# A change to a kernel

A Trainium2 kernel in raw Bass. Each change is traced through the code before it is run; then its result is given, and at the end why.

## The inputs

From the reference program:

~~~python
kernel_name = 'mk_macaron_d1_jaxref_r4_87b581'
_drawn_inputs = setup_inputs
def setup_inputs(seed: int=0):
    np.random.seed(seed)
    _w = jnp.asarray
    def _L0_attn_setup():
        import jax, jax.numpy as jnp
        import numpy as np
        EPS = 1e-15
        HEAD_DIM = 32
        PAD_VAL = 1.0
        key = jax.random.key(seed)
        k1, k2, k3, k4 = jax.random.split(key, 4)
        B, N, C = (2, 1024, 512)
        s = 1.0 / np.sqrt(C).astype(np.float32)
        x = jax.random.normal(k1, (B, N, C), jnp.float32)
        w_qkv = jax.random.normal(k2, (3 * C, C), jnp.float32) * s
        w_proj = jax.random.normal(k3, (C, C), jnp.float32) * s
        b_proj = jax.random.normal(k4, (C,), jnp.float32) * 0.01
        return {'x': x, 'w_qkv': w_qkv, 'w_proj': w_proj, 'b_proj': b_proj}
    _L0_attn_in = _L0_attn_setup()
    def _L0_ffn_setup():
        import jax, jax.numpy as jnp
        import numpy as np
        GROUP_SIZE = 64
        def ternary_quant(w_fp32, g=GROUP_SIZE):
            w = w_fp32.astype(jnp.bfloat16)
            w_g = w.reshape(-1, g)
            scale = jnp.clip(jnp.mean(jnp.abs(w_g), axis=-1, keepdims=True), 1e-08, None)
            q = jnp.clip(jnp.round(w_g / scale), -1, 1)
            w_hat = (q * scale).reshape(w.shape)
            return w + jax.lax.stop_gradient(w_hat - w)
        def rms_norm(x):
            eps = jnp.finfo(x.dtype).eps.astype(jnp.float32)
            xf = x.astype(jnp.float32)
            inv = jax.lax.rsqrt(jnp.mean(xf * xf, axis=-1, keepdims=True) + eps)
            return (xf * inv).astype(x.dtype)
        key = jax.random.key(seed)
        k1, k2, k3 = jax.random.split(key, 3)
        B, S, D = (2, 512, 512)
        H = 4 * D
        x = jax.random.normal(k1, (B, S, D), dtype=jnp.float32).astype(jnp.bfloat16)
        w_gate_up = jax.random.normal(k2, (2 * H, D), dtype=jnp.float32) * 0.02
        w_proj = jax.random.normal(k3, (D, H), dtype=jnp.float32) * 0.02
        return {'x': x, 'w_gate_up': w_gate_up, 'w_proj': w_proj}
    _L0_ffn_in = _L0_ffn_setup()
    _d = {'L0_attn_x': _L0_attn_in['x'], 'L0_attn_w_qkv': _L0_attn_in['w_qkv'], 'L0_attn_w_proj': _L0_attn_in['w_proj'], 'L0_attn_b_proj': _L0_attn_in['b_proj'], 'L0_ffn_w_gate_up': _L0_ffn_in['w_gate_up'], 'L0_ffn_w_proj': _L0_ffn_in['w_proj']}
    _x0 = _d['L0_attn_x']
    _d['L0_attn_x'] = jax.random.normal(jax.random.fold_in(jax.random.key(seed), 1), (4, 512, 512), dtype=_x0.dtype)
    del _x0
    return _d
def setup_inputs(seed=0):
    import zlib
    import numpy as np
    out = dict(_drawn_inputs(seed))
    spreads = {}
    factors = {'L0_attn_b_proj': 6.522}
    for name, (base, spread) in spreads.items():
        noise = np.random.default_rng([zlib.crc32(name.encode()), seed]).standard_normal(out[name].shape)
        drawn = base * np.exp(spread * noise) if base else spread * noise
        out[name] = jnp.asarray(drawn.astype(out[name].dtype))
    for name, factor in factors.items():
        out[name] = (out[name] * factor).astype(out[name].dtype)
    return out
~~~

## The kernel

This version passes the check below. Parts that the changes do not touch are left out, as marked.

~~~python
from contextlib import ExitStack
import concourse.bass as bass
from concourse import mybir
F32, F16, BF16 = mybir.dt.float32, mybir.dt.float16, mybir.dt.bfloat16
U16, U32 = mybir.dt.uint16, mybir.dt.uint32
ALU, ACT, AX = mybir.AluOpType, mybir.ActivationFunctionType, mybir.AxisListType
P = 128
BLOCKS, TOK, D = 4, 512, 512
HID = 2048
TILES = TOK // P
DC = D // P
HC = HID // P
QH = HID // 512
PIECE = 1024
GU_PIECES, PIECES = 16, 24
PE_TURNED = 6
WARM = 32
UNITS = 16
HEAD = 32
HPG = P // HEAD
HEADS = DC * HPG
V_W = HEAD + 1
KV_W = HPG * V_W
V_TILE = HEADS * V_W
V_AT = TILES * D
Q_AT = V_AT + TILES * V_TILE
HALF_AT = Q_AT + DC * TOK
CREDIT = 2
XN, HN = 2.0 ** 11, 2.0 ** 10
GU_OUT = 1.0 / XN
FFN_OUT = 0.5 / HN
WA, QK = 2.0 ** 12, 2.0 ** 8
QKV_OUT = QK / (XN * WA)
EARLY = 8
LAYER = BLOCKS * TILES
FFN_TILES = 2 * LAYER
def pair(i, q):
    if i < EARLY:
        return q * EARLY + i
    return 4 * i + q + (10 * BLOCKS if i >= LAYER else 0)
def bank_free(j):
    return j if j < 4 * EARLY else j + 1
def gu_out(i):
    return -GU_OUT if TILES <= i < EARLY else GU_OUT
def att_pair(b):
    return 4 * LAYER + 10 * b
def square_no(i, q):
    return (q * EARLY + i if i < EARLY else 4 * i + q) + 1
def pairs_until(p):
    return ((2, 4, 6, 7))[p - 4] if 4 <= p < 8 else 0 if p < 4 else 8 + 5 * (p - 7) // 4 if p < PIECES else 4 * EARLY
NORM_STEP = 4,4,5,5
TURN_X1 = (9, 9, 10, 11)
def act_signs(p):
    return p < PE_TURNED
def norms(p):
    return [t for t in range(TILES) if NORM_STEP[t] == p]
def step_pairs(p, behind=0, before=None):
    first = max(0, pairs_until(p - 1) - (behind if before is None else before))
    last = max(0, pairs_until(p) - behind)
    return [divmod(j, EARLY) for j in range(first, last if p < PIECES else 4 * EARLY)]
BEHIND = {i: (i - 2,) for i in range(18, FFN_TILES)}
BEHIND.update({8: (4,), 9: (5,), 10: (6, 7), 11: (8,), 12: (9, 10), 13: (11,), 14: (12,), 15: (13,), 16: (), 17: ()})
def proj_uses():
    ffn, kv, att, at = {}, {}, {}, 0
    for i in range(4):
        ffn[i] = at
        at += 1
    for i in range(EARLY, LAYER):
        for k in BEHIND[i]:
            ffn[k] = at
            at += 1
    for b in range(BLOCKS):
        kv[b] = at
        at += 2
# ... lines 75 to 82 left out
    for t in range(TILES):
        att[BLOCKS - 1, t] = at
        at += 1
    for i in range(LAYER + 2, FFN_TILES):
        for k in BEHIND[i]:
            ffn[k] = at
            at += 1
    for k in (FFN_TILES - 2, FFN_TILES - 1):
        ffn[k] = at
        at += 1
    return ffn, kv, att
FFN_USE, KV_USE, ATT_USE = proj_uses()
def units_summed(i, q=None):
    first, count = {8: (0, 6), 9: (6, 6), 10: (12, 4)}.get(i, (0, 0))
    cuts = [first + count * k // QH for k in range(QH + 1)]
    return range(cuts[0], cuts[QH]) if q is None else range(cuts[q], cuts[q + 1])
def units_cut(i):
    return range(4 * (i - 12), 4 * (i - 12) + 4) if 12 <= i < LAYER else range(0)
class Steps:
    def __init__(self, engine, sem):
        self.engine, self.sem, self.n = engine, sem, 0
    def done(self, instruction):
        instruction.then_inc(self.sem, 1)
        self.n += 1
        self.engine.wait_ge(self.sem, self.n)
def macaron_kernel(nc, x_in, w_qkv, w_proj, b_proj, w_gate_up, w_down, out):
    ctx = ExitStack()
    def sb(name, shape, dt):
        return ctx.enter_context(nc.sbuf_tensor(name, shape, dt))
    def pb(name, shape, dt):
        return ctx.enter_context(nc.psum_tensor(name, shape, dt))
    def sem(name):
        return ctx.enter_context(nc.semaphore(name))
    with ctx:
        gu_w = sb("gu_w", [P, DC, 2 * HID], BF16)
        down_w = sb("down_w", [P, HC, D], BF16)
# ... lines 119 to 153 left out
        def slot(i):
            return slots[:, (i % 8) * HID:(i % 8 + 1) * HID]
        def h_rows(i, q):
            return slot(i)[:, q * 512:(q + 1) * 512]
        def h_halves(i):
            rows = slot(i - 1).bitcast(F16) if i else xn[:, :, :, :].rearrange("p t r n -> p (t r n)")
            return rows.rearrange("p (r n) -> p r n", r=2)
        def h_turned(i):
            if i == 0:
                cols = att_w[:, 3 * HC * 256:4 * HC * 256]
            elif i == 1:
                cols = att_w[:, 0:HC * 256]
            else:
                cols = slot(i - 2).bitcast(F16)
            return cols.rearrange("p (r j q) -> p r j q", r=2, j=HC)
        def bank(ps, j):
            if j < 4 * EARLY and j % 3 == 2:
                return proj_ps[:, 0 if ps is gate_ps else 1, :]
            return ps[:, (j % 3 if j < 4 * EARLY else j) % 2, :]
        def silu_rows(j):
            if j < 4 * EARLY and j % 3 == 2:
                return o_buf[:, 1, :]
            return silu[:, (j % 3 if j < 4 * EARLY else j) % 2, :]
        def xT(m):
            return xT1 if m == 1 else xT0
        def k_tile(t):
            return slots[:, t * D:(t + 1) * D]
        def v_tile(t):
            return slots[:, V_AT + t * V_TILE:V_AT + (t + 1) * V_TILE].rearrange("p (h m) -> p h m", h=HEADS)
        def q_chunk(g):
            return slots[:, Q_AT + g * TOK:Q_AT + (g + 1) * TOK]
        def out_half(t):
            return slots[:, HALF_AT + t * 2 * KV_W:HALF_AT + (t + 1) * 2 * KV_W]
        oT = slot(4).bitcast(F16).rearrange("p (t r k q) -> p t r k q", t=TILES, r=2, k=DC)
        on = slot(6).bitcast(F16).rearrange("p (t r n) -> p t r n", t=TILES, r=2)
        def region(first, dt):
            return att_w[:, first:first + 1024].bitcast(dt)
        def w_raw(p):
            return slot(5 + p // 2)[:, PIECE * (p % 2):PIECE * (p % 2 + 1)]
        ident = slot(4)[:, PIECE:PIECE + P]
        w_row = (aw_raw[:, 0, :].bitcast(BF16), aw_raw[:, 1, :].bitcast(BF16),
                 aw_hl[:, :, :].rearrange("p r n -> p (r n)").bitcast(BF16), bias[:, :].bitcast(BF16))
        w_size = [region(1024 * i, BF16) for i in range(4)]
        w_scale = [region(1024 * i, BF16) for i in (4, 5, 6)]
        w_kept = [region(1024 * i, BF16) for i in (7, 8)]
        w_sign = [region(1024 * i, BF16) for i in (9, 15, 10, 11)]
        w_turn = [region(1024 * i, BF16) for i in (12, 13, 14)]
        gate_ps = pb("gate_ps", [P, 2, 512], F32)
        up_ps = pb("up_ps", [P, 2, 512], F32)
        proj_ps = pb("proj_ps", [P, 2, D], F32)
        sum_ps = pb("sum_ps", [P, PIECE], F32)
        x0_here = [sem(f"x0_here{t}") for t in range(TILES)]
        x_here = [sem(f"x_here{b}") for b in range(BLOCKS)]
        bias_here = sem("bias_here")
        first_here = [sem(f"first_here{p}") for p in range(PE_TURNED)]
        row_here = [sem(f"row_here{i}") for i in range(4)]
        wt_here = [sem(f"wt_here{i}") for i in range(3)]
        xT_here = [sem(f"xT_here{t}") for t in range(TILES)]
        hT_here = [sem(f"hT_here{r}") for r in range(2)]
        oT_here = [sem(f"oT_here{t}") for t in range(TILES)]
        aw_here = [sem(f"aw_here{i}") for i in range(2)]
        awT_here = [sem(f"awT_here{i}") for i in range(2)]
        out_stored = sem("out_stored")
        consts = sem("consts")
        blocks_set = sem("blocks_set")
        ident_zero = sem("ident_zero")
        ident_done = sem("ident_done")
        turned_done = sem("turned_done")
        size_done = sem("size_done")
        sign_done = sem("sign_done")
        bits_done = sem("bits_done")
        sums_done = sem("sums_done")
        s_done = sem("s_done")
        clip_done = sem("clip_done")
        diff_done = sem("diff_done")
        over_done = sem("over_done")
        near_done = sem("near_done")
        kept_done = sem("kept_done")
        wq_done = sem("wq_done")
# ... lines 233 to 239 left out
        gate_used = sem("gate_used")
        up_used = sem("up_used")
        sq_done = sem("sq_done")
        ss_done = sem("ss_done")
# ... lines 244 to 246 left out
        lo_done = sem("lo_done")
        proj_done = sem("proj_done")
        proj_used = sem("proj_used")
        xb_done = sem("xb_done")
        abs_done = sem("abs_done")
# ... lines 252 to 260 left out
        v_step = sem("v_step")
        gu_v = w_gate_up.rearrange("(s c q) d -> q s c d", s=2, c=HC)
        down_v = w_down.rearrange("(c q) h -> c q h", q=P)
        x_v = x_in.rearrange("b (t q) d -> b q t d", q=P)
        out_v = out.rearrange("b (t q) d -> b t q d", q=P)
        qkv_v = w_qkv.rearrange("(u q) d -> u q d", q=P)
        proj_v = w_proj.rearrange("(u q) d -> u q d", q=P)
        def x_tile(b, t):
            return xs[:, TILES * D * b + t * D:TILES * D * b + (t + 1) * D]
        def weights_place(p):
            if p < GU_PIECES:
                place = gu_w[:, :, :].rearrange("p k (s f) -> p s k f", s=2)[:, :, :, p * P:(p + 1) * P]
                return place, lambda w: w.rearrange("p (s k m) -> p s k m", s=2, k=DC)
            c, i = divmod(p - GU_PIECES, 2)
            return (down_w[:, 8 * i:8 * i + 8, c * P:(c + 1) * P],
                    lambda w: w.rearrange("p (j m) -> p j m", j=8))
        def piece_source(p):
            if p < GU_PIECES:
                return gu_v[:, :, p, :]
            return down_v[(p - GU_PIECES) // 2][:, PIECE * (p % 2):PIECE * (p % 2 + 1)]
        def wait_sign(engine, p):
            by_act = sum(act_signs(k) for k in range(p + 1))
            if act_signs(p):
                engine.wait_ge(sign_done, by_act)
            else:
                engine.wait_ge(bits_done, p + 1 - by_act)
        block = ctx.enter_context(nc.Block())
        @block.sync
        def _(sp):
            def load_x(b):
                sp.dma_start(xs[:, TILES * D * b:TILES * D * (b + 1)].rearrange("p (t d) -> p t d", t=TILES),
                             x_v[b]).then_inc(x_here[b], 16)
            def turn_piece(p):
                sp.wait_ge(row_here[p % 4], 16 * ((p - PE_TURNED) // 4 + 1))
                if p >= PE_TURNED + 3:
                    sp.wait_ge(size_done, p - 2)
                    wait_sign(sp, p - 3)
                sp.dma_start_transpose(w_turn[p % 3].rearrange("p (a m) -> p a m", a=8), w_row[p % 4])\
                  .then_inc(wt_here[p % 3], 16)
            def turn_x(m, t):
                sp.wait_ge(xn_done, TILES * m + t + 1)
                if 2 <= m <= 4:
                    sp.wait_ge(up_done, pair(4 * (0 if m == 2 else m - 1) + t, 3) + 1)
                elif 5 <= m <= 8:
                    sp.wait_ge(up_done, att_pair(m - 5) + 6)
                elif m >= 9:
                    sp.wait_ge(up_done, pair(LAYER + 4 * (m - 9) + t, 3) + 1)
                sp.dma_start_transpose(xT(m)[:, t, :, :, :].rearrange("p r k q -> p (r k) q"),
                                       xn[:, t, :, :].rearrange("p r n -> p (r n)")).then_inc(xT_here[t], 16)
            def turn_h(i):
                if i:
                    for r in range(2):
                        sp.wait_ge(hT_here[r], 16 * i)
                if i == 0:
                    for t in range(TILES):
                        sp.wait_ge(xT_here[t], 32)
                    sp.wait_ge(size_done, PIECES)
                    for p in range(PIECES - 3, PIECES):
                        wait_sign(sp, p)
                    sp.wait_ge(wq_done, PIECES - 2)
                if i == 1:
                    sp.wait_ge(wq_done, PIECES)
                if i == LAYER:
                    for t in range(TILES):
                        sp.wait_ge(oT_here[t], 16 * BLOCKS)
                for r, done in enumerate((hi_done, lo_done)):
                    sp.wait_ge(done, 4 * i + 4)
                    sp.dma_start_transpose(h_turned(i)[:, r, :, :], h_halves(i)[:, r, :]).then_inc(hT_here[r], 16)
            def turn_output(b, t):
                sp.wait_ge(olo_done, TILES * b + t + 1)
                sp.wait_ge(proj_done, (ATT_USE[b - 1, t] if b else FFN_USE[14]) + 1)
                sp.dma_start_transpose(oT[:, t, :, :, :].rearrange("p r k q -> p (r k) q"),
                                       on[:, t, :, :].rearrange("p r n -> p (r n)")).then_inc(oT_here[t], 16)
            def load_unit(u):
                src = qkv_v[u] if u < 12 else proj_v[u - 12]
                sp.dma_start(aw_raw[:, u % 2, :], src).then_inc(aw_here[u % 2], 16)
            def turn_unit(u):
                sp.wait_ge(awlo_done, u + 1)
                sp.dma_start_transpose(att5[:, :, :, u, :].rearrange("p r k m -> p (r k) m"),
                                       aw_cut[u % 2].rearrange("p r n -> p (r n)")).then_inc(awT_here[u % 2], 16)
            def store(i):
                b, t = divmod(i - LAYER, TILES)
                sp.wait_ge(proj_used, FFN_USE[i] + 1 + CREDIT)
                sp.dma_start(out_v[b, t], x_tile(b, t)).then_inc(out_stored, 16)
            for t in range(2):
                sp.dma_start(x_tile(0, t), x_v[0][:, t]).then_inc(x0_here[t], 16)
            for t in range(TILES):
                turn_x(0, t)
# ... lines 349 to 357 left out
            turn_h(2)
            sp.wait_ge(up_done, 4 * EARLY)
            load_x(3)
            turn_x(2, 0)
# ... lines 362 to 368 left out
            turn_h(7)
            for i in range(EARLY, LAYER):
                for u in units_cut(i):
                    if u == 0:
                        sp.wait_ge(abs_done, UNITS)
                        load_unit(0)
                        load_unit(1)
                    turn_unit(u)
                    if u + 2 < UNITS:
                        load_unit(u + 2)
                if i > EARLY:
                    turn_h(i - 1)
                turn_x(i // TILES + 1, i % TILES)
            for b in range(BLOCKS):
                if b == 0:
                    turn_h(LAYER - 1)
                    for k in range(2):
                        sp.wait_ge(awT_here[k], 16 * UNITS // 2)
                    sp.dma_start(bias[:, :], b_proj.rearrange("(o n) -> o n", o=1).broadcast_to([P, D]))\
                      .then_inc(bias_here, 16)
                for t in range(TILES):
                    turn_x(5 + b, t)
                for t in range(TILES):
                    turn_output(b, t)
            for i in range(LAYER, FFN_TILES):
                if i > LAYER:
                    turn_h(i - 1)
                if i < LAYER + 3 * TILES:
                    turn_x((i - LAYER) // TILES + 9, i % TILES)
                if i >= LAYER + 3:
                    store(i - 3)
            turn_h(FFN_TILES - 1)
            for i in range(FFN_TILES - 3, FFN_TILES):
                store(i)
            sp.wait_ge(out_stored, 16 * LAYER)
        @block.gpsimd
        def _(pool):
            nc.gpsimd.memset(ident, 0.0).then_inc(ident_zero, 1)
            nc.gpsimd.memset(neg_half[:, :], -0.5).then_inc(consts, 1)
            pool.wait_ge(ident_zero, 1)
            nc.gpsimd.affine_select(out=ident, in_=ident, compare_op=ALU.not_equal, fill=1.0, base=0,
                                    pattern=[[-1, P]], channel_multiplier=1).then_inc(ident_done, 1)
            pool.wait_ge(consts, 1)
            def rstd(m, t):
                pool.wait_ge(ve_done, TILES * m + t + 1)
                nc.gpsimd.tensor_tensor(rs[:, t:t + 1], ve[:, t:t + 1], neg_half[:, :], ALU.pow).then_inc(rs_done, 1)
            def inverse(i):
                k = i % 8
                pool.wait_ge(ms_done, i + 1)
                nc.gpsimd.tensor_tensor(inv[:, k:k + 1], ms[:, k:k + 1], neg_half[:, :], ALU.pow).then_inc(inv_done, 1)
            def load_piece(p):
                if p >= PE_TURNED + 4:
                    pool.wait_ge(wt_here[(p - 4) % 3], 16 * ((p - 4 - PE_TURNED) // 3 + 1))
                rows, src = w_row[p % 4], piece_source(p)
                if p < GU_PIECES:
                    rows = rows.rearrange("p (s d) -> p s d", s=2)
                nc.gpsimd.dma_start(rows, src).then_inc(row_here[p % 4], 16)
            for t in range(TILES):
                rstd(0, t)
            pool.wait_ge(first_here[4], 16)
            load_piece(PE_TURNED)
            load_piece(PE_TURNED + 1)
            pool.wait_ge(x_here[1], 16)
            load_piece(PE_TURNED + 2)
            load_piece(PE_TURNED + 3)
            for t in range(TILES):
                rstd(1, t)
                if t:
                    load_piece(PE_TURNED + 3 + t)
            for p in range(PE_TURNED + 7, PIECES):
                load_piece(p)
            nc.gpsimd.memset(kv_rhs[:, :, :], 0.0).then_inc(kv_zeroed, 1)
            for i in range(EARLY):
                inverse(i)
                if 3 <= i < 7:
                    rstd(2, i - 3)
            for i in range(EARLY, LAYER):
                rstd(i // TILES + 1, i % TILES)
                if i == 11:
                    pool.wait_ge(gmax_done, 1)
                    nc.gpsimd.partition_all_reduce(gall[:, :], gmax[:, :], P, bass.bass_isa.ReduceOp.max)\
                      .then_inc(gall_done, 1)
                inverse(i)
            for m in range(5, 9):
                for t in range(TILES):
                    rstd(m, t)
            for i in range(LAYER, FFN_TILES):
                if i < LAYER + 3 * TILES:
                    rstd((i - LAYER) // TILES + 9, i % TILES)
                inverse(i)
        @block.scalar
        def _(act):
            act.sem_inc(gate_used, CREDIT)
            def x_high(m, t):
# ... lines 463 to 465 left out
                if m == 2 and t == 0:
                    for r in range(2):
                        act.wait_ge(hT_here[r], 16)
                if m == 1:
                    act.wait_ge(rs_done, TILES + t + 1)
# ... lines 471 to 474 left out
            def centred(t):
                act.wait_ge(ve_done, TILES + t + 1)
                act.wait_ge(xn_done, TILES + t - 1)
                nc.scalar.activation(lnx[:, t % 2, :], x_tile(1, t), ACT.Identity, scale=-1.0,
                                     bias=mv[:, 2 * t:2 * t + 1]).then_inc(lnx_done, 1)
            def silu_gate(i, q):
                j = pair(i, q)
                act.wait_ge(gate_done, j + 1)
                act.wait_ge(up_used, bank_free(j))
                nc.scalar.activation(silu_rows(j), bank(gate_ps, j), ACT.Silu, scale=gu_out(i))\
                  .then_inc(gate_used, 1)
            def square(i, q):
                j = pair(i, q)
                act.wait_ge(up_used, j + 1 + CREDIT)
                if j:
                    act.wait_ge(sq_done, square_no(i, q) - 1)
                if i == LAYER and q == 0:
                    act.wait_ge(olo_done, LAYER)
                nc.scalar.activation(junk, h_rows(i, q), ACT.Square, accum_out=ssq[:, i % 8, q:q + 1])\
                  .then_inc(sq_done, 1)
            def h_high(i, q):
                if q == 0:
                    act.wait_ge(inv_done, i + 1)
                    if i:
                        act.wait_ge(lo_done, 4 * i)
                    else:
                        for t in range(TILES):
                            act.wait_ge(xT_here[t], 32)
                nc.scalar.activation(h_halves(i)[:, 0, q * 512:(q + 1) * 512], h_rows(i, q), ACT.Copy,
                                     scale=inv[:, i % 8:i % 8 + 1]).then_inc(hi_done, 1)
            def load_first(p):
                nc.scalar.dma_start(w_raw(p).rearrange("p (s d) -> p s d", s=2), piece_source(p))\
                  .then_inc(first_here[p], 16)
            def first_sizes(p):
                if p >= 4:
                    act.wait_ge(near_done, p - 3)
                for s in range(2):
                    act.wait_ge(turned_done, 2 * p + s + 1)
                    last = nc.scalar.activation(w_size[p % 4][:, 512 * s:512 * s + 512], proj_ps[:, s, :], ACT.Abs)
                last.then_inc(size_done, 1)
            def first_signs(p):
                if p >= 4:
                    act.wait_ge(wq_done, p - 3)
                for s in range(2):
                    last = nc.scalar.activation(w_sign[p % 4][:, 512 * s:512 * s + 512], proj_ps[:, s, :], ACT.Sign)
                last.then_inc(sign_done, 1)
            def sizes(p):
                if p < PE_TURNED:
                    first_sizes(p)
                elif p < PIECES:
                    act.wait_ge(wt_here[p % 3], 16 * ((p - PE_TURNED) // 3 + 1))
                    act.wait_ge(near_done, p - 3)
                    nc.scalar.activation(w_size[p % 4], w_turn[p % 3], ACT.Abs).then_inc(size_done, 1)
            def signs(p):
                if p < PE_TURNED:
                    first_signs(p)
                elif p < PIECES and act_signs(p):
                    act.wait_ge(wq_done, p - 3)
                    nc.scalar.activation(w_sign[p % 4], w_turn[p % 3], ACT.Sign).then_inc(sign_done, 1)
            def group_means(p):
                if p < PIECES:
                    act.wait_ge(sums_done, p + 1)
                    if p >= 3:
                        act.wait_ge(kept_done, p - 2)
                    nc.scalar.activation(w_scale[p % 3], sum_ps[:, :], ACT.Copy, scale=1.0 / 64).then_inc(s_done, 1)
# ... lines 540 to 542 left out
            for t in (2, 3):
                nc.scalar.dma_start(x_tile(0, t), x_v[0][:, t]).then_inc(x0_here[t], 16)
            for p in range(1, PE_TURNED):
                load_first(p)
# ... lines 547 to 597 left out
            def cut_high(u):
                act.wait_ge(aw_here[u % 2], 16 * (u // 2 + 1 + UNITS // 2))
                if u >= 2:
                    act.wait_ge(awT_here[u % 2], 16 * (u // 2))
                nc.scalar.activation(aw_cut[u % 2][:, 0, :], aw_raw[:, u % 2, :], ACT.Copy, scale=r_unit[:, u:u + 1])\
                  .then_inc(awhi_done, 1)
            def load_unit(u):
                if u >= 2:
                    act.wait_ge(abs_done, u - 1)
                src = qkv_v[u] if u < 12 else proj_v[u - 12]
                nc.scalar.dma_start(aw_raw[:, u % 2, :], src).then_inc(aw_here[u % 2], 16)
            def row_sum(u):
                act.wait_ge(aw_here[u % 2], 16 * (u // 2 + 1))
                if 0 < u < UNITS - 1:
                    load_unit(u + 1)
                if u:
                    act.wait_ge(abs_done, u)
                nc.scalar.activation(aw_hl[:, 1, :], aw_raw[:, u % 2, :], ACT.Abs, accum_out=rowsum[:, u:u + 1])\
                  .then_inc(abs_done, 1)
# ... lines 617 to 632 left out
            def output_high(b, t):
                act.wait_ge(up_used, att_pair(b) + 6 + t + 1 + CREDIT)
                if b:
                    act.wait_ge(oT_here[t], 16 * b)
                elif t == 0:
                    for r in range(2):
                        act.wait_ge(hT_here[r], 16 * LAYER)
                nc.scalar.activation(on[:, t, 0, :], o_buf[:, t % 2, :], ACT.Copy).then_inc(ohi_done, 1)
            for b in range(BLOCKS):
# ... lines 642 to 657 left out
                for t in range(TILES):
                    j = att_pair(b) + 6 + t
                    act.wait_ge(gate_done, j + 1)
                    if b:
                        act.wait_ge(olo_done, TILES * b)
                    nc.scalar.activation(out_half(t), gate_ps[:, j % 2, 0:2 * KV_W], ACT.Copy).then_inc(gate_used, 1)
                    if t:
                        output_high(b, t - 1)
# ... lines 666 to 671 left out
        def _(dve):
            step = Steps(dve, v_step)
            dve.sem_inc(up_used, CREDIT)
            dve.sem_inc(proj_used, CREDIT)
            step.done(nc.vector.memset(group_ones[:, :], 0.0))
            for h in range(2):
                nc.vector.memset(group_ones[64 * h:64 * h + 64, 64 * h:64 * h + 64], 1.0).then_inc(blocks_set, 1)
            def ln_stats(m, t):
# ... lines 680 to 683 left out
                elif m < 8:
                    dve.wait_ge(proj_used, FFN_USE[4 * (m - 4) + t] + 1 + CREDIT)
                else:
                    dve.wait_ge(xb_done, 4 * (m - 8) + t + 1)
                step.done(nc.vector.bn_stats(out=stats[:, t, :], in_=x_tile(m % 4, t)))
                step.done(nc.vector.bn_aggr(out=mv[:, 2 * t:2 * t + 2], in_=stats[:, t, :]))
                nc.vector.tensor_scalar(ve[:, t:t + 1], mv[:, 2 * t + 1:2 * t + 2], 1e-5, XN ** -2.0, ALU.add, ALU.mult)\
                  .then_inc(ve_done, 1)
            def ln_apply(m, t):
                dve.wait_ge(rs_done, TILES * m + t + 1)
                if TILES * m + t >= 2:
                    dve.wait_ge(xn_done, TILES * m + t - 1)
                nc.vector.tensor_scalar(lnx[:, t % 2, :], x_tile(m % 4, t), mv[:, 2 * t:2 * t + 1], rs[:, t:t + 1],
                                        ALU.subtract, ALU.mult).then_inc(lnx_done, 1)
            def x_low(m, t):
                dve.wait_ge(xhi_done, TILES * m + t + 1)
                if m == 1:
                    nc.vector.scalar_tensor_tensor(out=xn[:, t, 1, :], in0=lnx[:, t % 2, :], scalar=rs[:, t:t + 1],
                                                   in1=xn[:, t, 0, :], op0=ALU.mult, op1=ALU.subtract)\
                      .then_inc(xn_done, 1)
                    return
                nc.vector.tensor_tensor(xn[:, t, 1, :], lnx[:, t % 2, :], xn[:, t, 0, :], ALU.subtract)\
                  .then_inc(xn_done, 1)
            def hidden(i, q):
                j = pair(i, q)
                dve.wait_ge(up_done, j + 1)
                dve.wait_ge(gate_used, j + 1 + CREDIT)
                nc.vector.scalar_tensor_tensor(out=h_rows(i, q), in0=bank(up_ps, j), scalar=gu_out(i),
                                               in1=silu_rows(j), op0=ALU.mult, op1=ALU.mult).then_inc(up_used, 1)
            def mean_squares(i):
                k = i % 8
                dve.wait_ge(sq_done, square_no(i, 3))
                nc.vector.tensor_reduce(out=ss[:, k:k + 1], in_=ssq[:, k, :], axis=AX.X, op=ALU.add).then_inc(ss_done, 1)
                dve.wait_ge(ss_done, i + 1)
                nc.vector.tensor_scalar(ms[:, k:k + 1], ss[:, k:k + 1], HN ** -2.0 / HID, 1.1920929e-07 * HN ** -2.0,
                                        ALU.mult, ALU.add).then_inc(ms_done, 1)
            def h_low(i, q):
                dve.wait_ge(hi_done, 4 * i + q + 1)
                nc.vector.scalar_tensor_tensor(out=h_halves(i)[:, 1, q * 512:(q + 1) * 512], in0=h_rows(i, q),
                                               scalar=inv[:, i % 8:i % 8 + 1],
                                               in1=h_halves(i)[:, 0, q * 512:(q + 1) * 512], op0=ALU.mult,
                                               op1=ALU.subtract).then_inc(lo_done, 1)
            def ffn_out(i):
                use = FFN_USE[i]
                tile = x_tile(i // TILES % BLOCKS, i % TILES)
                dve.wait_ge(proj_done, use + 1)
                nc.vector.scalar_tensor_tensor(out=tile, in0=proj_ps[:, use % 2, :], scalar=FFN_OUT, in1=tile,
                                               op0=ALU.mult, op1=ALU.add).then_inc(proj_used, 1)
            def att_out(b, t):
                use = ATT_USE[b, t]
                tile = x_tile(b, t)
                dve.wait_ge(proj_done, use + 1)
                nc.vector.scalar_tensor_tensor(out=tile, in0=proj_ps[:, use % 2, :], scalar=y_scale[:, 0:1], in1=tile,
                                               op0=ALU.mult, op1=ALU.add).then_inc(proj_used, 1)
                dve.wait_ge(proj_used, use + 1 + CREDIT)
                nc.vector.tensor_tensor(tile, tile, bias[:, :], ALU.add).then_inc(xb_done, 1)
            def least_scale(p):
                if p < PIECES:
                    dve.wait_ge(s_done, p + 1)
                    nc.vector.tensor_scalar(w_scale[p % 3], w_scale[p % 3], 1e-8, None, ALU.max).then_inc(clip_done, 1)
            def difference(p):
                dve.wait_ge(clip_done, p + 1)
                nc.vector.tensor_tensor(w_scale[p % 3], w_scale[p % 3], w_size[p % 4], ALU.subtract)\
                  .then_inc(diff_done, 1)
            def over_half(p):
                dve.wait_ge(diff_done, p + 1)
                if p >= 2:
                    dve.wait_ge(wq_done, p - 1)
                nc.vector.tensor_tensor(w_kept[p % 2], w_size[p % 4], w_scale[p % 3], ALU.is_gt).then_inc(over_done, 1)
            def near(p):
                nc.vector.tensor_tensor(w_scale[p % 3], w_size[p % 4], w_scale[p % 3], ALU.add).then_inc(near_done, 1)
            def kept(p):
                dve.wait_ge(over_done, p + 1)
                dve.wait_ge(near_done, p + 1)
                nc.vector.tensor_tensor(w_kept[p % 2], w_kept[p % 2], w_scale[p % 3], ALU.mult).then_inc(kept_done, 1)
            def sign_bits(p):
                if p < PIECES and not act_signs(p):
                    dve.wait_ge(wt_here[p % 3], 16 * ((p - PE_TURNED) // 3 + 1))
                    dve.wait_ge(wq_done, p - 3)
                    nc.vector.tensor_scalar(w_sign[p % 4].bitcast(U16), w_turn[p % 3].bitcast(U16), 0x8000, None,
                                            ALU.bitwise_and).then_inc(bits_done, 1)
            def final_weights(p):
                place, shape = weights_place(p)
                wait_sign(dve, p)
                dve.wait_ge(kept_done, p + 1)
                if act_signs(p):
                    last = nc.vector.tensor_tensor(place, shape(w_kept[p % 2]), shape(w_sign[p % 4]), ALU.mult)
                else:
                    last = nc.vector.tensor_tensor(place.bitcast(U16), shape(w_kept[p % 2].bitcast(U16)),
                                                   shape(w_sign[p % 4].bitcast(U16)), ALU.bitwise_or)
                last.then_inc(wq_done, 1)
# ... lines 775 to 830 left out
            def largest_row_sums():
                dve.wait_ge(abs_done, UNITS)
                nc.vector.tensor_reduce(out=gmax[:, 0:1], in_=rowsum[:, 0:12], axis=AX.X, op=ALU.max)
                nc.vector.tensor_reduce(out=gmax[:, 1:2], in_=rowsum[:, 12:16], axis=AX.X, op=ALU.max)\
                  .then_inc(gmax_done, 1)
            def attention_scales():
# ... lines 837 to 846 left out
                nc.vector.tensor_scalar(y_scale[:, :], gexp[:, 0:1], gexp[:, 1:2], 0.25 / (QK * WA),
                                        ALU.mult, ALU.mult).then_inc(scales_done, 1)
                dve.wait_ge(scales_done, 1)
            def ffn_tile(i, m):
                for q in range(QH):
# ... lines 852 to 860 left out
                    if 12 <= i < LAYER:
# ... lines 862 to 865 left out
                        nc.vector.scalar_tensor_tensor(out=aw_cut[u % 2][:, 1, :], in0=aw_raw[:, u % 2, :],
                                                       scalar=r_unit[:, u:u + 1], in1=aw_cut[u % 2][:, 0, :],
                                                       op0=ALU.mult, op1=ALU.subtract).then_inc(awlo_done, 1)
                mean_squares(i)
                for k in BEHIND[i]:
# ... lines 871 to 875 left out
            def output_low(b, t):
                dve.wait_ge(ohi_done, TILES * b + t + 1)
                nc.vector.tensor_tensor(on[:, t, 1, :], o_buf[:, t % 2, :], on[:, t, 0, :], ALU.subtract)\
                  .then_inc(olo_done, 1)
            def attention_output(b, t):
                j = att_pair(b) + 6 + t
                if b or t:
                    dve.wait_ge(up_used, (j if t else att_pair(b)) + CREDIT)
                dve.wait_ge(up_done, j + 1)
                halves = (out_half(t).rearrange("p (h m) -> p h m", h=2 * HPG),
                          up_ps[:, j % 2, 0:2 * KV_W].rearrange("p (h m) -> p h m", h=2 * HPG))
                dve.wait_ge(gate_used, j + 1 + CREDIT)
                for s in range(2):
                    last = nc.vector.tensor_scalar(den[:, 8 * s:8 * s + 8], halves[s][:, :, HEAD], den_eps[:, 0:1],
# ... lines 890 to 892 left out
                if b or t >= 2:
                    dve.wait_ge(olo_done, TILES * b + max(t - 1, 0))
                for s in range(2):
                    last = nc.vector.tensor_tensor(
# ... lines 897 to 899 left out
                        .broadcast_to([P, 2 * HPG, HEAD]), ALU.mult)
                last.then_inc(up_used, 1)
                if t:
                    output_low(b, t - 1)
            for b in range(BLOCKS):
                for u in range(6):
                    if b == 0 and u < QH:
                        h_low(LAYER - 1, u)
                    if u < TILES:
# ... lines 909 to 911 left out
                    if u == 5:
                        if b == 0:
                            dve.wait_ge(kv_zeroed, 1)
                        dve.wait_ge(proj_done, KV_USE[b] + 2)
                        for e in range(HPG):
                            rows = slice(e * HEAD, e * HEAD + HEAD)
                            last = nc.vector.tensor_copy(
                                kv_rhs[rows, :, e * V_W:e * V_W + V_W].rearrange("p (c g) m -> p c g m", c=2),
                                proj_ps[rows, :, 0:2 * V_W].rearrange("p c (g m) -> p c g m", g=2))
                        last.then_inc(proj_used, 2)
                    dve.wait_ge(up_done, att_pair(b) + u + 1)
                    if u < 2:
                        nc.vector.tensor_scalar(k_tile(2 * u + 1), up_ps[:, u % 2, :], QKV_OUT, 0.0, ALU.mult, ALU.max)\
                          .then_inc(up_used, 1)
                    elif u < 4:
                        if b == 0:
                            for c in (2 * (u - 2), 2 * (u - 2) + 1):
                                nc.vector.memset(v_tile(c)[:, :, HEAD:V_W], 1.0).then_inc(ones_placed, 1)
                        nc.vector.tensor_scalar(v_tile(2 * (u - 2) + 1)[:, :, 0:HEAD],
                                                up_ps[:, u % 2, :].rearrange("p (h m) -> p h m", h=HEADS), QKV_OUT,
                                                None, ALU.mult).then_inc(up_used, 1)
                    else:
                        nc.vector.tensor_scalar(q_chunk(2 * (u - 4) + 1), up_ps[:, u % 2, :], QKV_OUT, 0.0, ALU.mult,
                                                ALU.max).then_inc(up_used, 1)
                    if 1 <= u <= TILES:
                        x_low(5 + b, u - 1)
                if b == 0:
                    ffn_out(14)
                    attention_output(0, 0)
                    attention_output(0, 1)
                    ffn_out(15)
                    attention_output(0, 2)
                    attention_output(0, 3)
                else:
                    if b == 1:
                        dve.wait_ge(bias_here, 16)
                    for t in range(TILES):
                        att_out(b - 1, t)
                        attention_output(b, t)
                output_low(b, TILES - 1)
            for i in range(LAYER, FFN_TILES):
                ffn_tile(i, (i - LAYER) // TILES + 9 if i < LAYER + 3 * TILES else None)
                if i == LAYER:
                    for t in range(TILES):
                        att_out(BLOCKS - 1, t)
            for q in range(QH):
                h_low(FFN_TILES - 1, q)
            ffn_out(FFN_TILES - 2)
            ffn_out(FFN_TILES - 1)
        @block.tensor
        def _(pe):
            def group_sums(p):
                if p < PIECES:
                    pe.wait_ge(size_done, p + 1)
                    if p:
                        pe.wait_ge(s_done, p)
                    for half in range(2):
                        mm = nc.tensor.matmul(sum_ps[:, 512 * half:512 * half + 512], group_ones[:, :],
                                              w_size[p % 4][:, 512 * half:512 * half + 512], start=True, stop=True)
                    mm.then_inc(sums_done, 1)
            def gate_up(i, q, first=0, width=512):
                j, m, t = pair(i, q), i // TILES + (4 if i >= LAYER else 0), i % TILES
                last = first + width == 512
                if j == 2:
                    pe.wait_ge(sign_done, PE_TURNED)
                for ps, done, used, at in ((gate_ps, gate_done, gate_used, 0), (up_ps, up_done, up_used, HID)):
                    pe.wait_ge(used, bank_free(j))
                    c = at + q * 512 + first
                    for k in range(DC):
                        for r in range(2):
                            mm = nc.tensor.matmul(bank(ps, j)[:, first:first + width], xT(m)[:, t, r, k, :],
                                                  gu_w[:, k, c:c + width], start=(k + r == 0),
                                                  stop=(k == DC - 1 and r == 1))
                    if last:
                        mm.then_inc(done, 1)
            def project(i):
                use = FFN_USE[i]
                pe.wait_ge(proj_used, use + 1)
                if i < 2:
                    pe.wait_ge(up_used, 4 * EARLY + CREDIT)
                for r in range(2):
                    pe.wait_ge(hT_here[r], 16 * (i + 1))
                    for j in range(HC):
                        mm = nc.tensor.matmul(proj_ps[:, use % 2, :], h_turned(i)[:, r, j, :], down_w[:, j, :],
                                              start=(r + j == 0), stop=(r == 1 and j == HC - 1))
                mm.then_inc(proj_done, 1)
            def project_attention(b, t):
                use = ATT_USE[b, t]
                pe.wait_ge(proj_used, use + 1)
                pe.wait_ge(oT_here[t], 16 * (b + 1))
                terms = [(k, r, s) for k in range(DC) for r, s in ((0, 0), (0, 1), (1, 0))]
                for m, (k, r, s) in enumerate(terms):
                    mm = nc.tensor.matmul(proj_ps[:, use % 2, :], oT[:, t, r, k, :],
                                          att5[:, s, k, 12:16, :].rearrange("p u m -> p (u m)"), start=(m == 0),
                                          stop=(m == len(terms) - 1))
                mm.then_inc(proj_done, 1)
            def attention_output(b, t):
                if t == 0:
                    pe.wait_ge(proj_used, KV_USE[b] + 2 + CREDIT)
                    pe.wait_ge(gate_used, att_pair(b) + 6 + CREDIT)
                    pe.wait_ge(up_used, att_pair(b) + 6 + CREDIT)
                j = att_pair(b) + 6 + t
                for ps, done, used, g0 in ((gate_ps, gate_done, gate_used, 0), (up_ps, up_done, up_used, 2)):
                    pe.wait_ge(used, j + 1)
                    for g in (g0, g0 + 1):
                        c = (g - g0) * KV_W
                        mm = nc.tensor.matmul(ps[:, j % 2, c:c + KV_W], q_chunk(g)[:, t * P:(t + 1) * P],
                                              kv_rhs[:, g, :], start=True, stop=True)
                    mm.then_inc(done, 1)
            def turn_first(p):
                pe.wait_ge(first_here[p], 16)
                if p:
                    pe.wait_ge(sign_done, p)
                for s in range(2):
                    for k in range(DC):
                        c = 512 * s + P * k
                        mm = nc.tensor.transpose(proj_ps[:, s, P * k:P * k + P], w_raw(p)[:, c:c + P], ident)
                    mm.then_inc(turned_done, 1)
            pe.wait_ge(blocks_set, 2)
            for n in range(WARM):
                nc.tensor.matmul(gate_ps[:, n % 2, 0:P], group_ones[:, :], group_ones[:, :], start=True, stop=True)
            pe.wait_ge(ident_done, 1)
            turn_first(0)
# ... lines 1035 to 1049 left out
            for p in range(4, PIECES + 1):
                pairs = [(i, q) for q, i in step_pairs(p) if (q, i) not in ((0, 0), (0, 1))]
                if p > 4 and len(pairs) < 2:
                    group_sums(p + 2)
                for n, (i, q) in enumerate(pairs):
                    if p > 4 and n == 1:
                        group_sums(p + 2)
                    if q == 0:
# ... lines 1058 to 1071 left out
            def qkv(b, u):
                for ps, done, used, side in ((gate_ps, gate_done, gate_used, 0), (up_ps, up_done, up_used, 1)):
                    part, c = u // 2, 2 * (u % 2) + side
                    pe.wait_ge(used, att_pair(b) + u + 1)
# ... lines 1076 to 1078 left out
                    for m, (k, r, s) in enumerate(terms):
# ... lines 1080 to 1082 left out
                        else:
                            lhs, rhs = att5[:, s, k, c, :], xT0[:, :, r, k, :]
                            dst = ps[:, u % 2, :].rearrange("p (t q) -> p t q", t=TILES)
                        mm = nc.tensor.matmul(dst, lhs, rhs, start=(m == 0), stop=(m == len(terms) - 1))
                    mm.then_inc(done, 1)
            def keys_values(b):
                pe.wait_ge(gate_used, att_pair(b) + 4 + CREDIT)
                pe.wait_ge(up_used, att_pair(b) + 4 + CREDIT)
                pe.wait_ge(ones_placed, TILES)
                for half in range(2):
                    pe.wait_ge(proj_used, KV_USE[b] + half + 1)
                    for g in (2 * half, 2 * half + 1):
                        c = (g - 2 * half) * V_W
                        for t in range(TILES):
                            for e in range(HPG):
                                at = g * P + e * HEAD
                                mm = nc.tensor.matmul(proj_ps[e * HEAD:e * HEAD + HEAD, half, c:c + V_W],
                                                      k_tile(t)[:, at:at + HEAD], v_tile(t)[:, HPG * g + e, :],
                                                      start=(t == 0), stop=(t == TILES - 1))
                    mm.then_inc(proj_done, 1)
            for b in range(BLOCKS):
                for u in range(5):
                    qkv(b, u)
                keys_values(b)
                qkv(b, 5)
                if b == 0:
                    project(14)
                    attention_output(0, 0)
                    attention_output(0, 1)
                    project(15)
                    attention_output(0, 2)
                    attention_output(0, 3)
                else:
                    for t in range(TILES):
                        project_attention(b - 1, t)
                        attention_output(b, t)
            for i in range(LAYER, FFN_TILES):
                pe.wait_ge(xT_here[i % TILES], 16 * (i // TILES + 5))
                for q in range(QH):
                    gate_up(i, q)
                if i == LAYER:
                    for t in range(TILES):
                        project_attention(BLOCKS - 1, t)
                for k in BEHIND[i]:
                    project(k)
            project(FFN_TILES - 2)
            project(FFN_TILES - 1)
_INS = ['L0_attn_x', 'L0_attn_w_qkv', 'L0_attn_w_proj', 'L0_attn_b_proj', 'L0_ffn_w_gate_up', 'L0_ffn_w_proj']
def kernel(**inputs):
    import numpy as _np
    import concourse.bacc as _bacc
    from concourse import mybir as _mybir
    from concourse.bass_utils import run_bass_kernel_spmd as _run
    nc = _bacc.Bacc("TRN2", target_bir_lowering=False, num_devices=1, dynamic_dma_scratch_size=8192)
    arrays, args = {}, []
    for name in _INS:
        a = _np.ascontiguousarray(inputs[name])
        arrays[f"in_{name}_dram"] = a
        args.append(nc.dram_tensor(f"in_{name}_dram", a.shape, _mybir.dt.from_np(a.dtype), kind="ExternalInput").ap())
    out = nc.dram_tensor("out_0_dram", (BLOCKS, TOK, D), _mybir.dt.float32, kind="ExternalOutput").ap()
    macaron_kernel(nc, *args, out)
    r = _run(nc, [arrays], core_ids=[0])
    return r.results[0]["out_0_dram"]
~~~

## The check

Each version is built for the chip and then run in the instruction-level simulator with its race detector on. The run must end, and the outputs must be finite and agree with the reference within bounds. A version can fail by a data race, a semaphore race, a deadlock, NaN or inf, wrong values, a read of memory that it has not written, or a refusal by the build. The simulator fills memory that was never written with NaN and refuses most reads of bytes that still belong to an earlier tile.

## Change 1, to the kernel above

~~~diff
--- before.py
+++ after.py
@@ -40,6 +40,7 @@
     return 4 * i + q + (10 * BLOCKS if i >= LAYER else 0)
 def bank_free(j):
     return j if j < 4 * EARLY else j + 1
+LAST_THIRD = max(j for j in range(4 * EARLY) if j % 3 == 2)
 def gu_out(i):
     return -GU_OUT if TILES <= i < EARLY else GU_OUT
 def att_pair(b):
@@ -398,9 +399,14 @@
                 if i >= LAYER + 3:
                     store(i - 3)
             turn_h(FFN_TILES - 1)
-            for i in range(FFN_TILES - 3, FFN_TILES):
+            for i in range(FFN_TILES - 3, FFN_TILES - 1):
                 store(i)
-            sp.wait_ge(out_stored, 16 * LAYER)
+            for s in range(2):
+                cols = slice(256 * s, 256 * s + 256)
+                sp.wait_ge(proj_used, FFN_USE[FFN_TILES - 1] + 1 + s + CREDIT)
+                sp.dma_start(out_v[BLOCKS - 1, TILES - 1][:, cols], x_tile(BLOCKS - 1, TILES - 1)[:, cols])\
+                  .then_inc(out_stored, 16)
+            sp.wait_ge(out_stored, 16 * (LAYER + 1))
         @block.gpsimd
         def _(pool):
             nc.gpsimd.memset(ident, 0.0).then_inc(ident_zero, 1)
@@ -729,6 +735,13 @@
                 dve.wait_ge(proj_done, use + 1)
                 nc.vector.scalar_tensor_tensor(out=tile, in0=proj_ps[:, use % 2, :], scalar=FFN_OUT, in1=tile,
                                                op0=ALU.mult, op1=ALU.add).then_inc(proj_used, 1)
+            def ffn_out_last():
+                use, tile = FFN_USE[FFN_TILES - 1], x_tile(BLOCKS - 1, TILES - 1)
+                for s in range(2):
+                    cols = slice(256 * s, 256 * s + 256)
+                    dve.wait_ge(proj_done, use + 1 + s)
+                    nc.vector.scalar_tensor_tensor(out=tile[:, cols], in0=proj_ps[:, use % 2, cols], scalar=FFN_OUT,
+                                                   in1=tile[:, cols], op0=ALU.mult, op1=ALU.add).then_inc(proj_used, 1)
             def att_out(b, t):
                 use = ATT_USE[b, t]
                 tile = x_tile(b, t)
@@ -957,7 +970,7 @@
             for q in range(QH):
                 h_low(FFN_TILES - 1, q)
             ffn_out(FFN_TILES - 2)
-            ffn_out(FFN_TILES - 1)
+            ffn_out_last()
         @block.tensor
         def _(pe):
             def group_sums(p):
@@ -988,13 +1001,25 @@
                 use = FFN_USE[i]
                 pe.wait_ge(proj_used, use + 1)
                 if i < 2:
-                    pe.wait_ge(up_used, 4 * EARLY + CREDIT)
+                    pe.wait_ge(up_used, LAST_THIRD + 1 + CREDIT)
                 for r in range(2):
                     pe.wait_ge(hT_here[r], 16 * (i + 1))
                     for j in range(HC):
                         mm = nc.tensor.matmul(proj_ps[:, use % 2, :], h_turned(i)[:, r, j, :], down_w[:, j, :],
                                               start=(r + j == 0), stop=(r == 1 and j == HC - 1))
                 mm.then_inc(proj_done, 1)
+            def project_last():
+                use = FFN_USE[FFN_TILES - 1]
+                pe.wait_ge(proj_used, use + 1)
+                for s in range(2):
+                    for r in range(2):
+                        pe.wait_ge(hT_here[r], 16 * FFN_TILES)
+                        for j in range(HC):
+                            mm = nc.tensor.matmul(proj_ps[:, use % 2, 256 * s:256 * s + 256],
+                                                  h_turned(FFN_TILES - 1)[:, r, j, :],
+                                                  down_w[:, j, 256 * s:256 * s + 256],
+                                                  start=(r + j == 0), stop=(r == 1 and j == HC - 1))
+                    mm.then_inc(proj_done, 1)
             def project_attention(b, t):
                 use = ATT_USE[b, t]
                 pe.wait_ge(proj_used, use + 1)
@@ -1126,7 +1151,7 @@
                 for k in BEHIND[i]:
                     project(k)
             project(FFN_TILES - 2)
-            project(FFN_TILES - 1)
+            project_last()
 _INS = ['L0_attn_x', 'L0_attn_w_qkv', 'L0_attn_w_proj', 'L0_attn_b_proj', 'L0_ffn_w_gate_up', 'L0_ffn_w_proj']
 def kernel(**inputs):
     import numpy as _np
~~~

### Trace

1. Hunks in order.
   - `LAST_THIRD`: a new constant over `j` in 0..31 with `j % 3 == 2`.
   - SP tail: `store` runs for two tiles. Two half-column stores of tile (3,3) follow, on `proj_used` and `out_stored`, and the final wait becomes `16 * (LAYER + 1)`.
   - DVE: new `ffn_out_last`, two 256-column reads of `proj_ps[:, use % 2, cols]` into `x_tile(3,3)`. It replaces `ffn_out(FFN_TILES - 1)`.
   - PE `project`: the wait for `i < 2` changes from `4 * EARLY + CREDIT` to `LAST_THIRD + 1 + CREDIT`.
   - PE: new `project_last`, two column groups in one `proj_ps` row with `proj_done` raised twice. It replaces `project(FFN_TILES - 1)`.

2. `LAST_THIRD`. The values 2, 5, ..., 29 satisfy `j % 3 == 2`, so it is 29. The wait becomes `up_used >= 32`, where it was 34. With the credit of 2, 32 means hidden passes j = 0..29 are complete. Does any later early pair touch `proj_ps`? For j = 30 and 31, `j % 3` is 0 and 1, so `bank` returns `gate_ps` or `up_ps` rows 0 and 1. Pair 29 put its gate into `proj_ps` row 0 and its up into row 1. `hidden` for 29 waits `gate_used >= 29 + 1 + CREDIT`, so the silu read of row 0 precedes the 30th increment, and `hidden` itself reads row 1. Both PSUM rows are free.

3. Did the stronger wait also cover `down_w`? `project(0)` reads every column of `down_w`, hence pieces 16..23. It waits `hT_here[r] >= 16`, and `turn_h(0)` waits `wq_done >= PIECES - 2` = 22, not 24. It also waits `lo_done >= 4`, which needs `h_low(0, 3)` from the DVE. The place of that call and of `final_weights(22)` and `final_weights(23)` against `hidden` 29..31 is in the left-out lines 775 to 830. No fault can be shown here from the printed code, and the question stays open.

4. Use numbers for the tail. FFN has 32 uses, keys/values 4 × 2 = 8, attention output 16: 56 in all. The last is `FFN_USE[31]` = 55 and tile 30 has 54. The middle of `proj_uses` is left out, but the printed end gives tiles 30 and 31 the final two numbers. So `use % 2` is 1 for tile 31 and 0 for tile 30.

5. Counts on `proj_used`. `project_last` waits `>= 56`: credit 2 plus 54 finished uses (0..53). Use 53 was the previous holder of row 1, so the row is free. After `ffn_out(30)` the count is 57, after half 0 it is 58, after half 1 it is 59. SP waits `55 + 1 + s + 2` = 58 and 59. Each store therefore follows the write of its own columns, and all increments come from one in-order engine.

6. Counts on `out_stored`. The loop stores tiles 16..28 (13 of them), the tail 29 and 30, and then two halves: 17 DMAs × 16 = 272. The wait is `16 * 17` = 272, reached only when everything has landed. No deadlock arises there.

7. DRAM and SBUF ranges. Half 0 covers columns 0..255 and half 1 columns 256..511, on both the `out_v[3, 3]` side and the `x_tile(3, 3)` side. The store of half 0 can overlap the DVE write of half 1, but their bytes are disjoint. The two DVE operations have no read-after-write between them. Their shapes are [128, 256] on every operand, with one fp32 PSUM input and one SBUF input, which is legal.

8. PE operands in `project_last`. `h_turned(31)[:, r, j, :]` is [128, 128] and `down_w[:, j, 256 * s:256 * s + 256]` is [128, 256], with output [128, 256] fp32. Each half runs 32 matmuls, first `start=True` and last `stop=True`. Both hi and lo halves of tile 31 are covered by `hT_here[r] >= 16 * 32`; `turn_h(31)` is the 32nd transpose of each. For s = 1 these waits are already met, so PE goes straight from half 0 to half 1.

9. Does the second `start=True` harm half 0? It clears the written bits of the whole 2 KiB bank, not the data (the Trainium skill, "PSUM — Partial Sum Buffer"). Half 0 has finished its group and nothing accumulates there again. Its values remain, so the arithmetic would be right.

10. Same-bank overlap. `proj_ps` is [128, 2, 512] fp32, so row 1 is 512 × 4 = 2048 bytes, exactly one bank, and both halves sit in it. PE attaches `mm.then_inc(proj_done, 1)` to the last matmul of half 0, raising `proj_done` to 56. DVE's wait for s = 0 is `proj_done >= use + 1` = 56, after which it reads `proj_ps[:, 1, 0:256]` on 128 partitions. Meanwhile PE issues 32 matmuls writing `proj_ps[:, 1, 256:512]`, on the same 128 partitions.

11. Does any line hold one back? PE has no wait on `proj_used` between s = 0 and s = 1; the only waits inside the loop are on `hT_here`, already met. DVE has no wait for 57 before its first read. `ffn_out(30)` precedes on DVE but needs only `proj_done` 55 and reads the other row, so it should finish during half 0's 32 matmuls. The first half's read then falls inside half 1's run of matmuls. The Trainium skill, "PSUM — Partial Sum Buffer", makes a TensorE write and a VectorE read of one bank and quadrant at once a collision even at disjoint columns; the reader mostly gets wrong data.

12. Comparison with the rest of the code. `turn_first` signals after each s, but there s selects a whole 512-column row, a separate bank. `keys_values` signals per `half`, also a separate bank. `gate_up` with a narrower `width` raises `done` only when `last` holds. The printed hand-offs keep the reader out of a bank until its writer has finished; `project_last` with `ffn_out_last` is the printed exception.

13. Weighing. Semaphore totals, stores, shapes and accumulation flags close. The weaker `up_used` wait is safe for PSUM, with its `down_w` side resting on unseen lines. The unordered PE write and DVE read of `proj_ps` bank 1 happens on practically every schedule, since half 1 starts the moment half 0 is signalled. The forecast is a PSUM bank conflict reported as a race at the final tile. The remaining doubt is whether the detector judges by bank or only by bytes.

Verdict before the run: it fails with a data race (chance of passing: 23 in 100).

### Result

The version failed with a data race.

~~~text
PsumBankConflict: PSUM bank conflict (core 0): DVE READ(proj_ps) and the earlier PE WRITE(proj_ps) both use PSUM bank 5, partitions 0-31, and nothing orders them: the earlier instruction is PE instruction #4404 and engine DVE is only synchronized with PE instructions through #4384.
Prior Instruction I-9563 :  PE Matmult out=[dt.float32@proj_ps_set+768:[[1024, 128], [1, 256]]] in=[dt.bfloat16@down_w_set+1792:[[8192, 128], [1, 256]], dt.float16@slots_set+22912:[[32768, 128], [1, 128]]] start_tensor_calc=False stop_tensor_calc=False tile_size=(128, 128) tile_position=(0, 0) 
Current Instruction I-4497 : DVE TensorScalarPtr wait:S[proj_done]>=56 out=[dt.float32@xs_set+7680:[[8192, 128], [1, 256]]] in=[dt.float32@proj_ps_set+512:[[1024, 128], [1, 256]], 0.00048828125, dt.float32@xs_set+7680:[[8192, 128], [1, 256]]] op0=AluOpType.mult reverse0=False op1=AluOpType.add reverse1=False apply_transpose=False is_tensor_scalar_addr=False is_scalar_tensor_tensor=True is_tensor_tensor_scan=False negate_second_output=False  update:S[proj_used]++1
~~~

## Trying a fix

Steps 10 and 11 found this: DVE I-4497 waits only for `proj_done` 56 and reads bank 5 from offset 512, while PE I-9563 writes offset 768. Half 1 needs the other `proj_ps` row, after `proj_used` 57 frees it; this keeps the overlap.

~~~diff
--- before.py
+++ after.py
@@ -741,5 +741,5 @@
                     cols = slice(256 * s, 256 * s + 256)
                     dve.wait_ge(proj_done, use + 1 + s)
-                    nc.vector.scalar_tensor_tensor(out=tile[:, cols], in0=proj_ps[:, use % 2, cols], scalar=FFN_OUT,
+                    nc.vector.scalar_tensor_tensor(out=tile[:, cols], in0=proj_ps[:, (use + s) % 2, cols], scalar=FFN_OUT,
                                                    in1=tile[:, cols], op0=ALU.mult, op1=ALU.add).then_inc(proj_used, 1)
             def att_out(b, t):
@@ -1011,10 +1011,10 @@
             def project_last():
                 use = FFN_USE[FFN_TILES - 1]
-                pe.wait_ge(proj_used, use + 1)
                 for s in range(2):
+                    pe.wait_ge(proj_used, use + 1 + s)
                     for r in range(2):
                         pe.wait_ge(hT_here[r], 16 * FFN_TILES)
                         for j in range(HC):
-                            mm = nc.tensor.matmul(proj_ps[:, use % 2, 256 * s:256 * s + 256],
+                            mm = nc.tensor.matmul(proj_ps[:, (use + s) % 2, 256 * s:256 * s + 256],
                                                   h_turned(FFN_TILES - 1)[:, r, j, :],
                                                   down_w[:, j, 256 * s:256 * s + 256],
~~~

Half 0 stays in row 1 and half 1 moves to row 0, so the DVE read and the PE write use different banks. The wait for 57 is met by `ffn_out(30)`, which needs only `proj_done` 55, so no cycle forms, and the totals stay 57 and 59. The remaining risk is the weaker `up_used` wait beside left-out lines, but the reported instruction lies at the final tile, after those uses. Chance of passing: 93 in 100.

The patched version passed the check.

The run confirms that the patched version passes, though it was not run on a chip. The patch cures the fault: half 1 uses row 0, after `ffn_out(30)` has read it. The first read may still overlap half 1's matmuls, but PE gives up its wait-free step from half 0 to half 1. No printed place shows the same slip. No run tested the weaker `up_used` wait alone.

## Why change 1 failed

The deciding rule is in the Trainium skill, "PSUM — Partial Sum Buffer", and the simulator enforces it: two engines must not use one bank and quadrant at once, even at disjoint columns.

Before the change, `project(FFN_TILES - 1)` raised `proj_done` once, after all 32 matmuls, and PE wrote nothing more to that bank.

By the skill page a chip would be harmed too: `PSUM_COLLISION`, with the reader mostly getting wrong data (not run).

The trace in hindsight. Steps 10 and 11 decided it, and they hold. The recounts of steps 2 and 4 to 6 hold as well: `LAST_THIRD` 29 with a wait of 32, 56 uses, `proj_used` 57, 58 and 59, and seventeen stores for 272.

Step 11's timing ("should finish during half 0's 32 matmuls") was an estimate; the missing order does not need it. Step 3 rested on left-out lines. The patched version keeps the weaker `up_used` wait and passes, so the simulator found no fault there. The doubt in step 13, bank or bytes, is settled: the detector judges by bank and partitions.

To carry over. When one PSUM result is split into column halves so that VectorE can drain the first while TensorE computes the second, check that the halves lie in different 2 KiB banks, or that a wait holds TensorE back; disjoint columns are not enough.
